# A change to a kernel

A Trainium2 kernel in raw Bass. Each change is traced through the code before it is run; then its result is given, and at the end why.

## The inputs

From the reference program:

~~~python
kernel_name = 'mk_gps_d2_gnn_r16_a80ff8'
~~~

The reference program's inputs, by name, type and shape:

~~~text
x: float32 [6250, 256]
src: int32 [100000]
dst: int32 [100000]
edge_weight: float32 [100000]
L0_gnn_w1: float32 [256, 256]
L0_gnn_gamma1: float32 [256]
L0_gnn_beta1: float32 [256]
L0_gnn_w2: float32 [256, 256]
L0_gnn_eps_weight: float32 [1]
L0_gnn_gamma_h: float32 [256]
L0_gnn_beta_h: float32 [256]
L0_mix_wq: float32 [256, 256]
L0_mix_bq: float32 [256]
L0_mix_wk: float32 [256, 256]
L0_mix_bk: float32 [256]
L0_mix_wv: float32 [256, 256]
L0_mix_bv: float32 [256]
L0_mix_wo: float32 [256, 256]
L0_mix_bo: float32 [256]
L0_ffn_router_w: float32 [32, 256]
L0_ffn_router_b: float32 [32]
L0_ffn_W1: float32 [32, 256, 64]
L0_ffn_b1: float32 [32, 64]
L0_ffn_W2: float32 [32, 64, 256]
L0_ffn_b2: float32 [32, 256]
L1_gnn_W1: float32 [256, 256]
L1_gnn_b1: float32 [256]
L1_gnn_W2: float32 [256, 256]
L1_gnn_b2: float32 [256]
L1_mix_W_qk: float32 [2, 256, 256]
L1_mix_b_qk: float32 [2, 256]
L1_mix_W_v: float32 [256, 256]
L1_mix_b_v: float32 [256]
L1_mix_gamma: float32 [256]
L1_mix_beta: float32 [256]
L1_ffn_W_fx: float32 [256, 512]
L1_ffn_b_fx: float32 [512]
L1_ffn_W_x: float32 [256, 512]
L1_ffn_b_x: float32 [512]
L1_ffn_W_slice: float32 [64, 64]
L1_ffn_b_slice: float32 [64]
L1_ffn_W_q: float32 [64, 64]
L1_ffn_W_k: float32 [64, 64]
L1_ffn_W_v: float32 [64, 64]
L1_ffn_W_out: float32 [512, 256]
L1_ffn_b_out: float32 [256]
L1_ffn_temperature: float32 [1, 8, 1, 1]
~~~

## The kernel

This version passes the check below. Parts that the changes do not touch are left out, as marked.

~~~python
from contextlib import ExitStack
import concourse.bass as bass
from concourse import mybir
F32 = mybir.dt.float32
I32 = mybir.dt.int32
BF16 = mybir.dt.bfloat16
ALU = mybir.AluOpType
ACT = mybir.ActivationFunctionType
AX = mybir.AxisListType
N, E, D = 6250, 100000, 256
P = 128
C = D // P
BODY = 2 * P
FULL = N // BODY
LAST = N - FULL * BODY
NTILE = 2 * FULL + 1
# ... lines 17 to 33 left out
def wait(eng, sem, value, gate=None):
    if isinstance(value, int):
        if value > 0:
            eng.wait_ge(sem, value)
        return
    eng.wait_ge(sem, value)
    if gate is not None:
        eng.sem_inc(gate, 1)
# ... lines 42 to 45 left out
def rows(ap, i, tiles, width=None):
    if len(tiles) == 2:
        return ap[bass.ds(i * BODY, BODY), :].rearrange("(j p) d -> p j d", p=P)
    return ap[FULL * BODY:N, :].rearrange("(j p) d -> p j d", j=1)
def bcast_rows(ap, n):
    return bass.AP(tensor=ap.tensor, offset=ap.offset, ap=[[0, P], [1, n]])
class Kit:
    pass
class Stage:
# ... lines 55 to 64 left out
                def _(pool):
                    for s in self.sems:
                        pool.sem_clear(s)
        self.ctx.close()
    def sem(self, name):
        if name in POOL_DMA:
            return self.pool_dma(name)
        s = self.ctx.enter_context(self.nc.semaphore(name + self.tag))
        self.sems.append(s)
        return s
    def pool_dma(self, name):
        return self.kit.ctx.enter_context(self.nc.semaphore(name + self.tag))
    def sb(self, name, shape, dt=F32):
        return self.ctx.enter_context(self.nc.sbuf_tensor(name + self.tag, shape, dt))
def pe_turn(kit, eng, bank, src, tiles, done):
    for j, w in enumerate(tiles):
        for c in range(C):
            ins = eng.transpose(bank[:, c * BODY + j * P:c * BODY + j * P + w],
                                src[0:w, j, c * P:(c + 1) * P], kit.ident[0:w, 0:w])
    ins.then_inc(done, 1)
def halves(ap):
    return ap.rearrange("p (c n) -> p c n", c=C)
# ... lines 87 to 90 left out
        self.first, self.last = n == 0, n == FULL
        self.tiles = (LAST,) if self.last else (P, P)
        self.w, self.k, self.wt = self.tiles[0], len(self.tiles), sum(self.tiles)
def pipeline(eng, *steps):
    for p in range(FULL + 1 + max(lag for _, lag in steps)):
        for step, lag in steps:
            if 0 <= p - lag <= FULL:
                step(Unit(p - lag))
def free(eng, sem, u, step=1, gate=None):
    wait(eng, sem, (u.n - (SLOTS - 1)) * step, gate)
class Slots:
    def __init__(self, st, name, shape, dt=F32, dma=None):
# ... lines 103 to 109 left out
    def load(self, eng, u, src):
        eng.dma_start(self.part(u), rows(src, u.n, u.tiles)).then_inc(self.sem[u.j], 16)
# ... lines 112 to 120 left out
class PipedNorm:
    def __init__(self, st, tag, src, width=D, dma="pool", xn=None):
# ... lines 123 to 127 left out
        self.xn = xn if xn is not None else Slots(st, f"pxn{tag}", [P, 2, width], dma=dma)
# ... lines 129 to 131 left out
    def moments(self, dve, u):
# ... lines 133 to 144 left out
        free(pool, self.xn_done, u, gate=gate)
        pool.tensor_tensor(self.rs[u][0:u.w, 0:u.k], self.ve[u][0:u.w, 0:u.k], self.k.mhalf[0:u.w, 0:u.k], ALU.pow).then_inc(self.rs_done, 1)
    def normalise(self, dve, u):
# ... lines 148 to 154 left out
def stage_setup(nc, kit, a, d):
    k = kit
    with Stage(nc, kit) as st:
# ... lines 158 to 168 left out
        step = st.sem("step")
# ... lines 170 to 174 left out
            def _(sp):
                full, rest = E // GE, E % GE
                even = full - full % 16
                sp.wait_ge(mset, 1)
                for to, name in ((epad_i[:, 0, :], "src"), (epad_i[:, 1, :], "dst"), (eew[:], "edge_weight")):
                    for g, n, w in ((0, even, GE), (even, full - even, GE), (full, 1, rest)):
                        sp.dma_start(to[g:g + n, 0:w].rearrange("g (c e) -> g c e", c=(16 if n == 1 else 1)),
                                     a[name][g * GE:g * GE + n * w].rearrange("(g c e) -> g c e", g=n, c=(16 if n == 1 else 1))).then_inc(eld, 16)
                sp.wait_ge(eld, EDGE_LOADS)
                sp.dma_start(d.dst.rearrange("(g e) -> g e", e=GE), epad_i[0:NG, 1, :]).then_inc(eld, 16)
                sp.wait_ge(eld, EDGE_LOADS + 16)
            @block.scalar
            def _(act):
                def load(dst, src):
                    act.dma_start(dst, src, allow_slow_non_contiguous=True).then_inc(wld, 16)
                    nload[0] += 1
# ... lines 191 to 321 left out
def stage_front(nc, kit, a, d):
    k = kit
    with Stage(nc, kit) as st:
        x = Slots(st, "x", [P, 2, D], dma="sp")
        xnT = Slots(st, "xnT", [P, C, BODY])
# ... lines 327 to 330 left out
        one_done, turned, xnT_done, key_psum, z_done, e_done, kf_done, sum_done, gsp, gpool = (
            st.sem(n) for n in "one_done turned xnT_done key_psum z_done e_done kf_done sum_done gsp gpool".split())
        with nc.Block() as block:
            @block.sync
            def _(sp):
                def load(u):
                    free(sp, nm.xn_done, u, gate=gsp)
                    x.load(sp, u, a["x"])
                pipeline(sp, (load, 0))
            @block.gpsimd
            def _(pool):
                def store(u):
                    wait(pool, nm.xn_done, u.n + 1, gpool)
                    nm.xn.store(pool, u, d.xn, D)
                pipeline(pool, (lambda u: nm.root(pool, u, gpool), 0), (store, 1))
                nm.xn.all_sent(pool)
            @block.vector
            def _(dve):
                for b in nm.xn.buf:
                    dve.memset(b[:, :, D:D + 1], 1.0).then_inc(one_done, 1)
                def moments(u):
                    x.landed(dve, u)
                    nm.moments(dve, u)
                def normalise(u):
# ... lines 355 to 357 left out
                def add_bias(u):
# ... lines 359 to 369 left out
            def _(act):
                def copy_xnT(u):
# ... lines 372 to 375 left out
                def exp(u):
# ... lines 377 to 382 left out
            def _(pe):
                pe.wait_ge(one_done, SLOTS)
                def turn(u):
# ... lines 386 to 395 left out
                def keys(u):
# ... lines 397 to 456 left out
class Side:
    XN = 3
    longest, follows = 1, False
    def __init__(self, st, a, d):
        self.st, self.k, self.a, self.d = st, st.kit, a, d
        self.xnT = st.sb("side_xnT", [P, C, P])
        self.loaded = [st.sem(f"side_loaded{j}") for j in range(self.XN)]
        self.turned, self.xnT_done = st.sem("side_turned"), st.sem("side_xnT_done")
        self.sp, self.act, self.dve, self.pe = (self.move, 0), {2: [(self.copy_xnT, 0)]}, {}, {0: [(self.turn, 0)]}
        self.make()
    def engine(self, sp=None, act=None, dve=None, pe=None):
        self.e_sp, self.e_act, self.e_dve, self.e_pe = sp, act, dve, pe
# ... lines 469 to 472 left out
    def turn(self, i, w):
# ... lines 474 to 478 left out
        ins.then_inc(self.turned, 1)
    def copy_xnT(self, i, w):
        act = self.e_act
        wait(act, self.turned, i + 1)
        wait(act, self.xnT_read, i)
        act.activation(self.xnT[:, :, 0:w], chunks(self.k.bank[2])[:, :, 0:w], ACT.Copy).then_inc(self.xnT_done, 1)
    def sp_end(self, sp):
        pass
class LinearAttention(Side):
    def make(self):
        st = self.st
        self.loads = 2
        self.xn = [st.sb(f"side_xn{j}", [P, D]) for j in range(self.XN)]
# ... lines 492 to 497 left out
        (self.q_psum, self.e_done, self.q_done, self.nrm_psum, self.nr_done, self.qn_done, self.mix_psum,
         self.s_done, self.back, self.half, self.xm_done, self.sent) = (
            st.sem("side_" + n) for n in "q_psum e_done q_done nrm_psum nr_done qn_done mix_psum s_done back half xm_done sent".split())
# ... lines 501 to 504 left out
    def move(self, i, w):
        sp, d = self.e_sp, self.d
        wait(sp, self.xm_done, i - self.XN + 1)
        sp.dma_start(self.xn[self.slot(i)][0:w, :], tile_rows(d.xn, i, w)).then_inc(self.loaded[self.slot(i)], 16)
        sp.dma_start(self.x[self.slot(i)][0:w, :], tile_rows(self.a["x"], i, w)).then_inc(self.loaded[self.slot(i)], 16)
# ... lines 510 to 512 left out
        sp, d, w = self.e_sp, self.d, width(i)
# ... lines 514 to 519 left out
    def query(self, i, w):
        pe, k = self.e_pe, self.k
        wait(pe, self.xnT_done, i + 1)
# ... lines 523 to 527 left out
    def exp(self, i, w):
# ... lines 529 to 548 left out
    def normalise(self, i, w):
# ... lines 550 to 555 left out
        dve.tensor_tensor(q[:, :, 0:w], q[:, :, 0:w], self.nr[:, :, 0:w], ALU.mult).then_inc(self.qn_done, 1)
# ... lines 557 to 564 left out
    def add_bias(self, i, w):
        act, k = self.e_act, self.k
# ... lines 567 to 571 left out
    def turn_back(self, i, w):
        pe, k = self.e_pe, self.k
        wait(pe, self.s_done, i + 1)
        wait(pe, self.half, i)
        for c in range(C):
            ins = pe.transpose(k.bank[6][0:w, c * P:(c + 1) * P], self.s[:, c, 0:w], k.ident[:])
        ins.then_inc(self.back, 1)
    def sum(self, i, w):
        dve, k, j = self.e_dve, self.k, self.slot(i)
        wait(dve, self.back, i + 1)
        self.has_loaded(dve, i)
        wait(dve, self.sent, 16 * i)
        dve.tensor_tensor(self.xm[0:w, :], k.bank[6][0:w, 0:D], self.x[j][0:w, :], ALU.add).then_inc(self.half, 1)
        wait(dve, self.half, i + 1)
        dve.tensor_tensor(self.xm[0:w, :], self.xm[0:w, :], self.xn[j][0:w, :], ALU.add).then_inc(self.xm_done, 1)
# ... lines 587 to 592 stand in the diff
        self.d = d
        self.xn = [st.sb(f"side_xn{j}", [P, 2, D + 1]) for j in range(self.XN)]
        self.loaded = [st.sem(f"side_loaded{j}") for j in range(self.XN)]
        self.xnT = st.sb("side_xnT", [P, C, BODY])
        self.z = st.sb("side_z", [P, 2, D])
        self.h = [chunks(k.wq0[:, c, :]) for c in range(C)]
        self.t = [st.sb(f"side_t{j}", [P, D]) for j in range(self.T)]
        self.stored = [st.sem(f"side_stored{j}") for j in range(self.T)]
        self.A, self.AT, self.qb, self.lam = k.m0, k.wg1, k.ks, st.sb("lam", [P, C, D])
        self.mean_var, self.lam_stat = st.sb("lam_mv", [P, C, 2]), st.sb("lam_stat", [P, C, 6])
        self.rsum, self.dev, self.scl, self.shf = (st.sb("lam_" + n, [P, C]) for n in "rsum dev scl shf".split())
# ... lines 604 to 617 stand in the diff
    def engine(self, sp=None, act=None, dve=None, pe=None):
        self.e_sp, self.e_act, self.e_dve, self.e_pe = sp, act, dve, pe
        if dve is not None:
            for t in self.xn:
# ... lines 622 to 633 stand in the diff
        sp, w = self.e_sp, width(i)
        sp.wait_ge(self.t_done, i + 1)
        sp.dma_start(tile_rows(self.d.t2, i, w), self.t[i % self.T][0:w, :]).then_inc(self.stored[i % self.T], 16)
    def sp_end(self, sp):
        for i in range(NTILE - self.SENT, NTILE):
# ... lines 639 to 663 stand in the diff
                ins = pe.matmul(k.bank[3][0:w, j * D:(j + 1) * D], self.xnT[:, c, j * P:j * P + w], k.wkv1[:, c, 0:D], start=(c == 0), stop=(c == C - 1))
        ins.then_inc(self.k_psum, 1)
    def add_bias(self, u, _):
        if u >= self.KEYS:
            return
        dve, k, tiles = self.e_dve, self.k, self.tiles(u)
# ... lines 670 to 675 stand in the diff
        if u >= self.KEYS:
            return
        act, tiles = self.e_act, self.tiles(u)
        z = self.z[0:tiles[0], 0:len(tiles), :]
        wait(act, self.z_done, u + 1)
        act.activation(z, z, ACT.Exp).then_inc(self.e_done, 1)
    def sum(self, u, _):
        if u >= self.KEYS:
            return
# ... lines 685 to 695 stand in the diff
        at = slice(i * P, i * P + w)
        wait(dve, self.t_psum, i - 1)
        dve.tensor_tensor(self.h[i % 2][:, :, 0:w], k.accT[:, :, at], over_halves(k.dinv[:, at], w), ALU.mult).then_inc(self.scaled, 1)
    def relu(self, i, w):
        act, k, h = self.e_act, self.k, self.h[i % 2]
# ... lines 701 to 704 left out
    def product(self, i, w):
        pe, k = self.e_pe, self.k
        wait(pe, self.h_done, i + 1)
        wait(pe, self.own_done, i)
        for c in range(C):
            ins = pe.matmul(k.bank[6][0:w, 0:D], self.h[i % 2][:, c, 0:w], k.wg2[:, c, :], start=(c == 0), stop=(c == C - 1))
        ins.then_inc(self.t_psum, 1)
    def scale_t(self, i, w):
        act, k = self.e_act, self.k
        wait(act, self.t_psum, i + 1)
        wait(act, self.stored[i % self.T], 16 * (i // self.T))
        wait(act, self.t_turned, i - self.T + 1)
        act.activation(self.t[i % self.T][0:w, :], k.bank[6][0:w, 0:D], ACT.Copy, scale=k.wdeg[0:w, i:i + 1]).then_inc(self.t_done, 1)
    def turn_t(self, i, w):
        pe, k = self.e_pe, self.k
        wait(pe, self.t_done, i + 1)
        for c in range(C):
            ins = pe.transpose(k.bank[6][:, c * P:c * P + w], self.t[i % self.T][0:w, c * P:(c + 1) * P], k.ident[0:w, 0:w])
        ins.then_inc(self.t_turned, 1)
    def own(self, i, w):
        dve, k = self.e_dve, self.k
        wait(dve, self.t_turned, i + 1)
        dve.tensor_copy(k.accT[:, :, i * P:i * P + w], chunks(k.bank[6])[:, :, 0:w]).then_inc(self.own_done, 1)
    def vec(self, ins):
        self.n_vec += 1
        ins.then_inc(self.lam_vec, 1)
        self.e_dve.wait_ge(self.lam_vec, self.n_vec)
    def divide(self):
        dve, k = self.e_dve, self.k
        self.n_vec = 0
        dve.wait_ge(self.summed, self.KEYS)
        for c in range(C):
            self.vec(dve.reciprocal(self.rsum[:, c:c + 1], k.bank[4 + c][:, D:D + 1]))
            self.vec(dve.tensor_scalar(self.A[:, c, :], k.bank[4 + c][:, 0:D], self.rsum[:, c:c + 1], None, ALU.mult))
# ... lines 739 to 745 stand in the diff
        ins.then_inc(self.a_turned, 1)
    def copy_AT(self):
        dve, k = self.e_dve, self.k
        dve.wait_ge(self.a_turned, 1)
        for o in range(C):
            ins = dve.tensor_copy(self.AT[:, o, :], k.bank[2 + o][:, 0:D])
        self.vec(ins)
    def values(self):
        pe, k = self.e_pe, self.k
        pe.wait_ge(self.lam_vec, 5)
        for c in range(C):
            for o in range(C):
                ins = pe.matmul(k.bank[4 + c][:, 0:D], self.AT[:, o, c * P:(c + 1) * P], k.wkv1[:, o, D:2 * D], start=(o == 0), stop=(o == C - 1))
        ins.then_inc(self.lam_psum, 1)
    def moments(self):
        dve, k = self.e_dve, self.k
        dve.wait_ge(self.lam_psum, 1)
        for c in range(C):
            self.vec(dve.tensor_tensor(self.lam[:, c, :], k.bank[4 + c][:, 0:D], k.bkv1[:, D:2 * D], ALU.add))
            self.vec(dve.bn_stats(self.lam_stat[:, c, :], self.lam[:, c, :]))
            self.vec(dve.bn_aggr(self.mean_var[:, c, :], self.lam_stat[:, c, :]))
    def deviation(self):
# ... lines 768 to 770 left out
    def normalise(self):
# ... lines 772 to 780 left out
    def queries(self):
# ... lines 782 to 795 left out
class Slices:
    XN, LG, SENT = 4, 4, 7
    longest, follows = 5, True
    def __init__(self, st, a, d):
        k = self.k = st.kit
        self.d = d
        self.xn = [st.sb(f"side_xn{j}", [P, D]) for j in range(self.XN)]
        self.x = [st.sb(f"side_x{j}", [P, D]) for j in range(self.XN)]
        self.loaded = [st.sem(f"side_loaded{j}") for j in range(self.XN)]
        self.xnT = k.ks[:]
# ... lines 806 to 812 left out
        self.mx = [st.sb(f"side_mx{j}", [P, HEADS]) for j in range(2)]
        self.tot = st.sb("side_tot", [P, HEADS])
        (self.scaled, self.h_done, self.turned2, self.xnT_done, self.mixed, self.x3_half, self.x3_done, self.stat_done, self.mv_done, self.sd_done, self.rs_done,
         self.xn3_done, self.turned3, self.xnT3_done, self.lg_psum, self.lg_done, self.mx_done, self.sub_done, self.e_done,
         self.tot_done, self.sw_done, self.summed, self.sw_turned, self.swT_done) = (
            st.sem("side_" + n) for n in ("scaled h_done turned2 xnT_done mixed x3_half x3_done stat_done mv_done sd_done rs_done "
# ... lines 819 to 823 left out
    def engine(self, sp=None, act=None, dve=None, pe=None):
        self.e_sp, self.e_act, self.e_dve, self.e_pe = sp, act, dve, pe
    def has_loaded(self, eng, i):
        eng.wait_ge(self.loaded[i % self.XN], 32 * (i // self.XN + 1))
# ... lines 828 to 833 left out
    def move(self, i, w):
        sp, d, j = self.e_sp, self.d, i % self.XN
        wait(sp, self.x3_done, i - self.XN + 1)
        sp.dma_start(self.xn[j][0:w, :], tile_rows(d.xn, i, w)).then_inc(self.loaded[j], 16)
        sp.dma_start(self.x[j][0:w, :], tile_rows(d.x2, i, w)).then_inc(self.loaded[j], 16)
# ... lines 839 to 841 left out
        sp, w = self.e_sp, width(i)
# ... lines 843 to 849 left out
    def scale(self, i, w):
# ... lines 851 to 854 left out
    def relu(self, i, w):
# ... lines 856 to 901 left out
    def normalise(self, i, w):
# ... lines 903 to 928 left out
    def below_max(self, i, w):
        dve, k, lg, mx = self.e_dve, self.k, self.lg[i % self.LG], self.mx[i % 2]
# ... lines 931 to 938 left out
    def exp(self, i, w):
# ... lines 940 to 951 left out
    def sums(self, i, w):
        pe, k, lg = self.e_pe, self.k, self.lg[i % self.LG]
        wait(pe, self.sw_done, i + 1)
        last = i == NTILE - 1
# ... lines 956 to 972 left out
def stage_aggregate(nc, kit, a, d, table, side_of, count=False):
# ... lines 974 to 977 left out
    with Stage(nc, kit) as st:
# ... lines 979 to 991 left out
        gsp, gact, gpool, fetched = st.sem("gsp"), st.sem("gact"), st.sem("gpool"), st.pool_dma("fetched")
# ... lines 993 to 1097 left out
        ma, mb = m[0][:, 0, :], m[1][:, 0, :]
# ... lines 1099 to 1196 left out
            def _(sp):
                side.engine(sp=sp)
                def general(eng):
                    general_sp(eng)
                    main_sp(eng)
                either(sp, main_sp, general)
                side.sp_end(sp)
            @block.gpsimd
            def _(pool):
                either(pool, main_pool, general_pool)
            @block.scalar
            def _(act):
                side.engine(act=act)
                def general(eng):
                    general_act(eng)
                    sides(side.act)
                either(act, main_act, general)
            @block.vector
            def _(dve):
                side.engine(dve=dve)
                either(dve, main_dve, general_dve)
            @block.tensor
            def _(pe):
                side.engine(pe=pe)
                either(pe, main_pe, general_pe)
def coefficients(nc, st, kit, stats, gamma, beta, scale, shift, tag):
    mv = st.sb("bmv" + tag, [P, C, 2])
    sd = st.sb("bsd" + tag, [P, C])
    s1, s2, s3 = st.sem("bm" + tag), st.sem("bs" + tag), st.sem("bc" + tag)
# ... lines 1226 to 1240 left out
        def _(act):
            act.wait_ge(s1, 1)
            act.activation(sd[:], mv[:, :, 1], ACT.Sqrt, bias=kit.eps[:]).then_inc(s2, 1)
# ... lines 1244 to 1246 left out
def stage_gnn_first(nc, kit, a, d):
    k = kit
    with Stage(nc, kit) as st:
# ... lines 1250 to 1264 left out
        with nc.Block() as block:
            @block.sync
            def _(sp):
                def first(dst, src):
                    sp.dma_start(dst, src, allow_slow_non_contiguous=True).then_inc(wfirst, 16)
                def load(dst, src):
                    sp.dma_start(dst, src, allow_slow_non_contiguous=True).then_inc(wld, 16)
                    nload[0] += 1
# ... lines 1273 to 1393 left out
def stage_gnn_second(nc, kit, a, d):
    k = kit
    with Stage(nc, kit) as st:
# ... lines 1397 to 1399 left out
        h_done, u_done, kept, stat_done, spread = (st.sem(s) for s in ("h_done", "u_done", "kept", "stat_done", "spread"))
# ... lines 1401 to 1403 left out
            def _(sp):
                for i in range(NBLK):
                    at, w = block_of(i)
                    wait(sp, kept, i - 1)
                    sp.dma_start(nb[i % 2][:, 0:w], bcast_rows(d.deg[1, at:at + w], w)).then_inc(n_loaded[i % 2], 16)
                    if i == 1:
                        sp.dma_start(k.dinv[:, 0:N], bcast_rows(d.deg[0, 0:N], N)).then_inc(spread, 16)
                sp.wait_ge(spread, 16)
            @block.scalar
            def _(act):
                for i in range(NBLK):
                    at, w = block_of(i)
                    wait(act, u_done, i - 1)
                    for c in range(C):
                        ins = act.activation(hT[i % 2][:, c, 0:w], k.accT[:, c, at:at + w], ACT.Relu, bias=k.t1[:, c:c + 1], scale=k.s1[:, c:c + 1])
                    ins.then_inc(h_done, 1)
# ... lines 1420 to 1436 left out
            def _(pe):
                for i in range(NBLK):
                    at, w = block_of(i)
                    wait(pe, h_done, i + 1)
                    wait(pe, kept, i - 1)
                    for o in range(C):
                        for c in range(C):
                            ins = pe.matmul(k.bank[2 * (i % 2) + o][:, 0:w], k.w2T[:, c, o * P:(o + 1) * P], hT[i % 2][:, c, 0:w], start=(c == 0), stop=(c == C - 1))
                    ins.then_inc(u_done, 1)
# ... lines 1446 to 1471 left out
def stage_route(nc, kit, a, d):
    k = kit
    LASTT = NTILE - 1
    with Stage(nc, kit) as st:
# ... lines 1476 to 1482 left out
        with Stage(nc, kit) as sr:
# ... lines 1484 to 1486 left out
            xnT = Slots(sr, "xnT", [P, C, BODY])
            lgall = sr.sb("lgall", wide)
            eq = sr.sb("eq", wide)
            mx = sr.sb("mx", [P, NTILE])
            first = sr.sb("first", [P, NTILE])
# ... lines 1492 to 1495 left out
            ones = sr.sb("ones_h", [P, P], BF16)
# ... lines 1497 to 1504 left out
            r_done, back, x1_done, turned, xnT_done, lg_psum, lg_done, ranked, one_done, placed, counted, slot_done, numbered, tab_done, tab_turned, widened = (
                sr.sem(n) for n in "r_done back x1_done turned xnT_done lg_psum lg_done ranked one_done placed counted slot_done numbered tab_done tab_turned widened".split())
            gpool = sr.sem("gpool")
# ... lines 1508 to 1516 left out
            with nc.Block() as block:
                @block.sync
                def _(sp):
                    def load(u):
                        free(sp, x1_done, u)
                        xm.load(sp, u, d.xm)
# ... lines 1523 to 1544 left out
                def _(act):
                    def relu(u):
# ... lines 1547 to 1550 left out
                    def copy_xnT(u):
# ... lines 1552 to 1634 left out
                def _(pe):
# ... lines 1636 to 1642 left out
                    def turn(u):
# ... lines 1644 to 1676 left out
def stage_experts(nc, kit, a, d, one, rank, tstart, tails):
# ... lines 1678 to 1680 left out
    with Stage(nc, kit) as st:
# ... lines 1682 to 1694 left out
        padded, turned, xT_done, hid, h_done, out_psum, y_done = (st.sem(n) for n in "padded turned xT_done hid h_done out_psum y_done".split())
        pages = d.xs.rearrange("(n p) d -> n p d", p=P)
        def tiles(eng, *steps):
            for p in range(SORTED + max(lag for _, lag in steps)):
                for step, lag in steps:
                    if 0 <= p - lag < SORTED:
                        step(p - lag)
        with nc.Block() as block:
            @block.gpsimd
            def _(pool):
                def load(t):
                    r = t % DEEP
                    tails.landed(pool, t)
                    wait(pool, turned, t - DEEP + 1)
                    x = pool.value_load(k.tile_page[0:1, t:t + 1], min_val=0, max_val=EXPERTS * REGION - 1)
                    pool.dma_start(xt[r][:], pages[bass.ds(x, 1), :, :].rearrange("a p d -> p (a d)")).then_inc(x_loaded[r], 16)
                tiles(pool, (load, 0))
                for j in range(DEEP):
                    pool.wait_ge(x_loaded[j], 16 * (SORTED // DEEP))
            @block.sync
            def _(sp):
                sp.wait_ge(padded, 2 * DEEP)
                def load(t):
                    r = t % DEEP
                    wait(sp, out_psum, t - DEEP + 1)
                    e = sp.value_load(k.tile_expert[0:1, t:t + 1], min_val=0, max_val=EXPERTS - 1)
                    sp.dma_start(w1[r][:, 0:H2 + 1], a["expert_in"][bass.ds(e, 1), :, :].rearrange("a p h -> p (a h)")).then_inc(w_loaded[r], 16)
                    sp.dma_start(w2[r][0:HID + 1, :], a["expert_out"][bass.ds(e, 1), :, :].rearrange("a h d -> h (a d)")).then_inc(v_loaded[r], 16)
                tiles(sp, (load, 0))
            @block.tensor
            def _(pe):
                pe.wait_ge(padded, 2 * DEEP + 2)
                def turn(t):
# ... lines 1728 to 1732 left out
                    ins.then_inc(turned, 1)
# ... lines 1734 to 1749 left out
            def _(dve):
# ... lines 1751 to 1756 left out
                def copy_xT(t):
                    wait(dve, turned, t + 1)
                    wait(dve, hid, t - 1)
                    dve.tensor_copy(xT[t % 2][:], chunks(k.bank[t % 2])).then_inc(xT_done, 1)
                def index(t):
                    wide = [P, NTILE, EXPERTS]
                    if t == 40:
                        dve.tensor_tensor(mine[:], one[:], tstart[:].rearrange("p (a e) -> p a e", a=1).to_broadcast(wide), ALU.mult).then_inc(mine_done, 1)
                    if t == 42:
                        dve.wait_ge(mine_done, 1)
                        dve.tensor_reduce(start[:], mine[:], AX.X, ALU.add).then_inc(start_done, 1)
# ... lines 1768 to 1789 left out
def stage_second_front(nc, kit, a, d):
    k = kit
    with Stage(nc, kit) as st:
        x1 = Slots(st, "x1", [P, 2, D], dma="sp")
        x2 = Slots(st, "x2", [P, 2, D], dma="sp")
# ... lines 1795 to 1804 stand in the diff
                def load(u):
                    free(sp, x2_done, u, gate=gsp)
                    x1.load(sp, u, d.x1)
                def store_x2(u):
                    wait(sp, x2_done, u.n + 1, gsp)
                    x2.store(sp, u, d.x2)
                def store_xn(u):
                    wait(sp, nm.xn_done, u.n + 1, gsp)
                    nm.xn.store(sp, u, d.xn)
                def store_t(u):
                    wait(sp, t_done, u.n + 1, gsp)
                    t.store(sp, u, d.t1)
                pipeline(sp, (load, 0), (store_x2, 3), (store_xn, 4), (store_t, 5))
                t.all_sent(sp)
                x2.all_sent(sp)
                nm.xn.all_sent(sp)
            @block.gpsimd
            def _(pool):
                def gather(u):
                    free(pool, x2_done, u, gate=gpool)
                    for j, w in enumerate(u.tiles):
                        pool.indirect_dma_start(y[j][u][0:w, :], None, d.ys, bass.IndirectOffsetOnAxis(ap=k.slot_i[0:w, 2 * u.n + j:2 * u.n + j + 1], axis=0)).then_inc(y[j].sem[u.j], 16)
                pipeline(pool, (gather, 0), (lambda u: nm.root(pool, u, gpool), 2))
            @block.vector
            def _(dve):
                def add_experts(u):
                    x1.landed(dve, u)
                    x2.sent(dve, u)
                    free(dve, nm.xn_done, u)
                    for j, w in enumerate(u.tiles):
                        y[j].landed(dve, u)
                        ins = dve.tensor_tensor(x2[u][0:w, j, :], x1[u][0:w, j, :], y[j][u][0:w, :], ALU.add)
                    ins.then_inc(x2_done, 1)
                    wait(dve, x2_done, u.n + 1)
                    nm.moments(dve, u)
                def normalise(u):
# ... lines 1841 to 1855 stand in the diff
                    act.activation(k.accT[:, :, bass.ds(u.n * BODY, u.wt)], halves(k.bank[3][:])[:, :, 0:u.wt], ACT.Copy).then_inc(own_done, 1)
                def scale(u):
                    t.sent(act, u)
                    free(act, t_turned, u)
                    wait(act, t_psum, u.n + 1, gact)
                    for j, w in enumerate(u.tiles):
                        ins = act.activation(t[u][0:w, j, :], k.bank[1][0:w, j * D:(j + 1) * D], ACT.Copy, scale=k.wdeg[0:w, bass.ds(u.n * 2 + j, 1)])
                    ins.then_inc(t_done, 1)
                pipeline(act, (copy_xnT, 3), (own, 5), (scale, 4))
            @block.tensor
            def _(pe):
                def turn(u):
                    wait(pe, nm.xn_done, u.n + 1)
                    wait(pe, xnT_done, u.n)
                    pe_turn(k, pe, k.bank[0], nm.xn[u], u.tiles, turned)
                def products(u):
                    wait(pe, xnT_done, u.n + 1)
                    wait(pe, t_done, u.n)
                    for j, w in enumerate(u.tiles):
# ... lines 1875 to 1911 stand in the diff
    NC4 = HS // P
    with Stage(nc, kit) as st:
        Tt = st.sb("Tt", [P, NC4, D + 1])
        T = st.sb("T", [P, C, HS])
        norm = st.sb("norm", [1, HS])
        t_read, t_turned, t_out = st.sem("t_read"), st.sem("t_turned"), st.sem("t_out")
        with nc.Block() as block:
            @block.vector
            def _(dve):
                for c in range(NC4):
                    dve.tensor_copy(Tt[:, c, 0:D], k.bank[3 + c // 2][:, c % 2 * D:(c % 2 + 1) * D])
                dve.tensor_copy(Tt[:, :, D], k.bank[5][:, 0:NC4]).then_inc(t_read, 1)
                dve.wait_ge(t_turned, 1)
                for c in range(C):
                    dve.tensor_copy(T[:, c, :], k.bank[c][:])
                dve.tensor_copy(norm[:], k.bank[2][0:1, :]).then_inc(t_out, 1)
            @block.tensor
            def _(pe):
                pe.wait_ge(t_read, 1)
                for c in range(NC4):
                    for o in range(C):
                        pe.transpose(k.bank[o][:, c * P:(c + 1) * P], Tt[:, c, o * P:(o + 1) * P], k.ident[:])
                    ins = pe.transpose(k.bank[2][0:1, c * P:(c + 1) * P], Tt[:, c, D:D + 1], k.ident[:])
                ins.then_inc(t_turned, 1)
# ... lines 1936 to 1940 left out
        (raw_psum, tok_done, qkv_psum, qk_done, v_done, att_psum, max_done, sub_done, exp_done, tot_done,
         att_turned, atT_done, o_psum, oT_done, m_psum, m_done, moved) = (
            st.sem(n) for n in ("raw_psum tok_done qkv_psum qk_done v_done att_psum max_done sub_done exp_done tot_done "
# ... lines 1944 to 1949 left out
        with nc.Block() as block:
# ... lines 1951 to 1983 left out
            def _(dve):
                dve.wait_ge(raw_psum, 1)
                dve.tensor_scalar(rn[:], by_head(b[1]), 1e-5, None, ALU.add).then_inc(max_done, 1)
                dve.wait_ge(max_done, 1)
                dve.reciprocal(rn[:], rn[:]).then_inc(max_done, 1)
                dve.wait_ge(max_done, 2)
                dve.tensor_tensor(tokT[:], by_head(b[0]), rn[:], ALU.mult).then_inc(tok_done, 1)
# ... lines 1991 to 1993 left out
                dve.tensor_reduce(peak[:], by_head(b[5]), AX.X, ALU.max).then_inc(max_done, 1)
                dve.wait_ge(max_done, 3)
                dve.tensor_tensor(at[:], by_head(b[5]), each(peak), ALU.subtract).then_inc(sub_done, 1)
                dve.wait_ge(exp_done, 1)
                dve.tensor_reduce(tot[:], at[:], AX.X, ALU.add).then_inc(tot_done, 1)
# ... lines 1999 to 2013 left out
            def _(act):
                act.wait_ge(qkv_psum, 2)
                act.activation(kT[:], by_head(b[3]), ACT.Copy).then_inc(qk_done, 1)
                act.wait_ge(qkv_psum, 3)
                act.activation(vv[:], by_head(b[4]), ACT.Copy).then_inc(v_done, 1)
                act.wait_ge(sub_done, 1)
                act.activation(at[:], at[:], ACT.Exp, scale=SDIM ** -0.5).then_inc(exp_done, 1)
            @block.sync
            def _(sp):
                sp.wait_ge(m_done, 1)
                sp.dma_start(k.mout[SLICES:2 * SLICES, :, :], odd[:]).then_inc(moved, 16)
                sp.wait_ge(moved, 16)
def stage_out(nc, kit, a, d, out):
# ... lines 2027 to 2029 left out
    with Stage(nc, kit) as st:
        swT = Slots(st, "swT", [P, 2, HS], dma="sp")
        y = Slots(st, "y", [P, 2, D], dma="pool")
        y_psum, a_done, y_done, gpool = (st.sem(n) for n in "y_psum a_done y_done gpool".split())
        with nc.Block() as block:
            @block.sync
            def _(sp):
                def load(u):
                    free(sp, y_psum, u)
                    at = u.n * BODY
                    if u.last:
                        cut = lambda t: t.rearrange("p (q n) -> p q n", n=P)[:, :, 0:LAST]
                        sp.dma_start(cut(swT[u][:, 0, :]), cut(d.swT[at:at + P, :])).then_inc(swT.sem[u.j], 16)
                    else:
                        sp.dma_start(swT[u][:], d.swT[at:at + BODY, :].rearrange("(j p) n -> p j n", p=P)).then_inc(swT.sem[u.j], 16)
                pipeline(sp, (load, 0))
            @block.gpsimd
            def _(pool):
                def store(u):
                    wait(pool, y_done, u.n + 1, gpool)
                    y.store(pool, u, out)
                pipeline(pool, (store, 0))
                y.all_sent(pool)
# ... lines 2053 to 2067 left out
            def _(pe):
                def product(u):
                    swT.landed(pe, u)
                    wait(pe, a_done, u.n - 3)
                    for j, w in enumerate(u.tiles):
                        for c in range(NC4):
                            ins = pe.matmul(k.bank[4 + u.n % 4][0:w, j * D:(j + 1) * D], swT[u][:, j, c * P:c * P + w], k.mout[:, c, :], start=(c == 0), stop=(c == NC4 - 1))
                    ins.then_inc(y_psum, 1)
                pipeline(pe, (product, 0))
# ... lines 2077 to 2081 left out
        def sb(name, shape, dt=F32):
            return ctx.enter_context(nc.sbuf_tensor(name, shape, dt))
        def dram(name, shape, dt=F32):
            return nc.dram_tensor("d_" + name, shape, dt).ap()
        k.bank = [ctx.enter_context(nc.psum_tensor(f"bank{b}", [P, 512], F32)) for b in range(8)]
        d.xn = dram("xn", [N, D])
# ... lines 2088 to 2098 left out
        k.ident = sb("ident", [P, P])
        k.tri = sb("tri", [P, P])
        k.hmask = sb("hmask", [P, P])
        k.ones = sb("ones", [P, P])
# ... lines 2103 to 2124 left out
        k.s1 = sb("s1", [P, C])
        k.t1 = sb("t1", [P, C])
        k.s2 = sb("s2", [P, C])
# ... lines 2128 to 2145 left out
        stage_aggregate(nc, k, a, d, d.xn, LinearAttention, count=True)
# ... lines 2147 to 2149 left out
        k.wkv1 = sb("wkv1", [P, C, 2 * D])
# ... lines 2151 to 2157 left out
        k.bkv1 = sb("bkv1", [P, 2 * D])
        k.bxs = sb("bxs", [P, 2 * D])
        k.bk1row = sb("bk1row", [P, D])
# ... lines 2161 to 2168 left out
        k.bk1c = sb("bk1c", [P, C])
# ... lines 2170 to 2203 left out
~~~

## The check

Each version is built for the chip and then run in the instruction-level simulator with its race detector on. The run must end, and the outputs must be finite and agree with the reference within bounds. A version can fail by a data race, a semaphore race, a deadlock, NaN or inf, wrong values, a read of memory that it has not written, or a refusal by the build. The simulator fills memory that was never written with NaN and refuses most reads of bytes that still belong to an earlier tile.

## Change 1, to the kernel above

~~~diff
--- before.py
+++ after.py
@@ -587,6 +587,7 @@
 class Between:
     XN, T, SENT = 3, 3, 5
     KEYS = FULL + 1
+    FIRST = KEYS // 2 + 2
     longest, follows = 4, True
     def __init__(self, st, a, d):
         k = self.k = st.kit
@@ -604,14 +605,23 @@
         (self.one, self.turned, self.xnT_done, self.k_psum, self.z_done, self.e_done, self.summed,
          self.scaled, self.h_done, self.t_psum, self.t_done, self.t_turned, self.own_done) = (
             st.sem("side_" + n) for n in "one turned xnT_done k_psum z_done e_done summed scaled h_done t_psum t_done t_turned own_done".split())
+        self.kmax = st.sb("kmax", [P, C, self.KEYS])
+        self.mx, self.mb = st.sb("mx", [P, C]), st.sb("mb", [P, C, P])
+        self.key_psum, self.max_done, self.mx_done, self.mb_done, self.mb_psum, self.shift_done = (
+            st.sem("side_" + n) for n in "key_psum max_done mx_done mb_done mb_psum shift_done".split())
         self.lam_vec, self.a_turned, self.lam_psum, self.dev_done, self.mq_psum = (
             st.sem(n) for n in "lam_vec a_turned lam_psum dev_done mq_psum".split())
-        end = self.KEYS + 1
-        self.pe = {0: [(self.turn, 0)], 2: [(self.turn_t, 3), (self.once(end + 2, self.turn_A), 0), (self.once(end + 4, self.values), 0), (self.once(end + 7, self.queries), 0)],
-                   4: [(self.keys, 0)], 6: [(self.sum, 1)], 10: [(self.product, 2)]}
-        self.act = {0: [(self.scale_t, 3)], 2: [(self.copy_xnT, 0)], 3: [(self.once(end + 5, self.deviation), 0)], 6: [(self.relu, 2)], 13: [(self.exp, 0)]}
-        self.dve = {(0, "b"): [(self.scale, 2), (self.own, 3)],
-                    (1, "a"): [(self.add_bias, 0), (self.once(end + 1, self.divide), 0), (self.once(end + 3, self.copy_AT), 0), (self.once(end + 4, self.moments), 0),
+        first = self.FIRST
+        end = first + self.KEYS + 1
+        self.pe = {0: [(self.max_turn(0), 0), (self.turn, first)],
+                   2: [(self.turn_t, 3), (self.once(end + 2, self.turn_A), 0), (self.once(end + 4, self.values), 0), (self.once(end + 7, self.queries), 0)],
+                   4: [(self.max_keys(0), 0), (self.keys, first)], 6: [(self.sum, first + 1)], 8: [(self.max_turn(1), 0)],
+                   10: [(self.product, 2), (self.once(first - 1, self.spread), 0)], 12: [(self.max_keys(1), 0)]}
+        self.act = {0: [(self.scale_t, 3)], 2: [(self.max_copy(0), 0), (self.copy_xnT, first)], 3: [(self.once(end + 5, self.deviation), 0)], 6: [(self.relu, 2)],
+                    10: [(self.max_copy(1), 0)], 13: [(self.exp, first)]}
+        self.dve = {(0, "a"): [(self.greatest(1), 1), (self.once(first - 1, self.greatest_of_all), 0), (self.once(first, self.shift), 0)],
+                    (0, "b"): [(self.scale, 2), (self.own, 3)],
+                    (1, "a"): [(self.greatest(0), 0), (self.add_bias, first), (self.once(end + 1, self.divide), 0), (self.once(end + 3, self.copy_AT), 0), (self.once(end + 4, self.moments), 0),
                                (self.once(end + 6, self.normalise), 0), (self.once(end + 8, self.copy_mq), 0)]}
     def once(self, at, step):
         return lambda i, w: step() if i == at else None
@@ -622,12 +632,20 @@
                 dve.memset(t[:, :, D:D + 1], 1.0).then_inc(self.one, 1)
     def tiles(self, u):
         return (P, P) if u < FULL else (LAST,)
+    def load(self, n):
+        sp, j, u, before = self.e_sp, n % self.XN, n % self.KEYS, n - self.XN
+        tiles = self.tiles(u)
+        if before >= self.KEYS:
+            wait(sp, self.summed, before - self.KEYS + 1)
+        else:
+            wait(sp, self.turned, before + 1)
+        sp.dma_start(self.xn[j][0:tiles[0], 0:len(tiles), 0:D], rows(self.d.xn, u, tiles)).then_inc(self.loaded[j], 16)
     def move(self, i, w):
-        sp, d = self.e_sp, self.d
-        if i < self.KEYS:
-            tiles, j = self.tiles(i), i % self.XN
-            wait(sp, self.summed, i - self.XN + 1)
-            sp.dma_start(self.xn[j][0:tiles[0], 0:len(tiles), 0:D], rows(d.xn, i, tiles)).then_inc(self.loaded[j], 16)
+        for n in (2 * i, 2 * i + 1):
+            if n < self.KEYS:
+                self.load(n)
+        if 0 <= i - self.FIRST + 1 < self.KEYS:
+            self.load(self.KEYS + i - self.FIRST + 1)
         if i >= self.SENT:
             self.send(i - self.SENT)
     def send(self, i):
@@ -639,25 +657,80 @@
             self.send(i)
         for j in range(self.T):
             sp.wait_ge(self.stored[j], 16 * ((NTILE - 1 - j) // self.T + 1))
+    def turn_unit(self, n, u):
+        pe, k = self.e_pe, self.k
+        pe.wait_ge(self.loaded[n % self.XN], 16 * (n // self.XN + 1))
+        wait(pe, self.xnT_done, n)
+        pe_turn(k, pe, k.bank[2], self.xn[n % self.XN], self.tiles(u), self.turned)
+    def copy_unit(self, n, u):
+        act, size = self.e_act, sum(self.tiles(u))
+        wait(act, self.turned, n + 1)
+        act.activation(self.xnT[:, :, 0:size], halves(self.k.bank[2][:])[:, :, 0:size], ACT.Copy).then_inc(self.xnT_done, 1)
+    def max_turn(self, h):
+        return lambda i, w: self.turn_unit(2 * i + h, 2 * i + h) if 2 * i + h < self.KEYS else None
+    def max_copy(self, h):
+        def step(i, w):
+            u = 2 * i + h
+            if u < self.KEYS:
+                wait(self.e_act, self.key_psum, u)
+                self.copy_unit(u, u)
+        return step
+    def max_keys(self, h):
+        def step(i, w):
+            u = 2 * i + h
+            if u >= self.KEYS:
+                return
+            pe, k, n = self.e_pe, self.k, sum(self.tiles(u))
+            wait(pe, self.xnT_done, u + 1)
+            wait(pe, self.max_done, u)
+            for o in range(C):
+                for c in range(C):
+                    ins = pe.matmul(k.bank[3][:, o * BODY:o * BODY + n], k.wkv1[:, c, o * P:(o + 1) * P], self.xnT[:, c, 0:n], start=(c == 0), stop=(c == C - 1))
+            ins.then_inc(self.key_psum, 1)
+        return step
+    def greatest(self, h):
+        def step(i, w):
+            u = 2 * i + h
+            if u >= self.KEYS:
+                return
+            dve, n = self.e_dve, sum(self.tiles(u))
+            wait(dve, self.key_psum, u + 1)
+            dve.tensor_reduce(self.kmax[:, :, u:u + 1], halves(self.k.bank[3][:])[:, :, 0:n], AX.X, ALU.max).then_inc(self.max_done, 1)
+        return step
+    def greatest_of_all(self):
+        dve, k = self.e_dve, self.k
+        dve.wait_ge(self.max_done, self.KEYS)
+        dve.tensor_reduce(self.mx[:], self.kmax[:], AX.X, ALU.max).then_inc(self.mx_done, 1)
+        dve.wait_ge(self.mx_done, 1)
+        dve.tensor_tensor(self.mx[:], self.mx[:], k.bk1c[:], ALU.add).then_inc(self.mx_done, 1)
+        dve.wait_ge(self.mx_done, 2)
+        for c in range(C):
+            ins = dve.tensor_scalar(self.mb[:, c, :], k.ones[:], self.mx[:, c:c + 1], None, ALU.mult)
+        ins.then_inc(self.mb_done, 1)
+    def spread(self):
+        pe, k = self.e_pe, self.k
+        pe.wait_ge(self.mb_done, 1)
+        for c in range(C):
+            ins = pe.matmul(k.bank[4][:, c * P:(c + 1) * P], self.mb[:, c, :], k.ident[:], start=True, stop=True)
+        ins.then_inc(self.mb_psum, 1)
+    def shift(self):
+        dve, k = self.e_dve, self.k
+        dve.wait_ge(self.mb_psum, 1)
+        dve.tensor_tensor(k.bkv1[:, 0:D], k.bk1row[:], k.bank[4][:, 0:D], ALU.subtract).then_inc(self.shift_done, 1)
     def turn(self, u, _):
-        if u >= self.KEYS:
-            return
-        pe, k = self.e_pe, self.k
-        pe.wait_ge(self.loaded[u % self.XN], 16 * (u // self.XN + 1))
-        wait(pe, self.xnT_done, u)
-        pe_turn(k, pe, k.bank[2], self.xn[u % self.XN], self.tiles(u), self.turned)
+        if u < self.KEYS:
+            self.turn_unit(self.KEYS + u, u)
     def copy_xnT(self, u, _):
-        if u >= self.KEYS:
-            return
-        act, n = self.e_act, sum(self.tiles(u))
-        wait(act, self.turned, u + 1)
-        wait(act, self.k_psum, u)
-        act.activation(self.xnT[:, :, 0:n], halves(self.k.bank[2][:])[:, :, 0:n], ACT.Copy).then_inc(self.xnT_done, 1)
+        if u < self.KEYS:
+            wait(self.e_act, self.key_psum, self.KEYS)
+            wait(self.e_act, self.k_psum, u)
+            self.copy_unit(self.KEYS + u, u)
     def keys(self, u, _):
         if u >= self.KEYS:
             return
         pe, k = self.e_pe, self.k
-        wait(pe, self.xnT_done, u + 1)
+        wait(pe, self.xnT_done, self.KEYS + u + 1)
+        wait(pe, self.max_done, self.KEYS)
         wait(pe, self.z_done, u)
         for j, w in enumerate(self.tiles(u)):
             for c in range(C):
@@ -670,6 +743,7 @@
         w, n = tiles[0], len(tiles)
         wait(dve, self.k_psum, u + 1)
         wait(dve, self.summed, u)
+        dve.wait_ge(self.shift_done, 1)
         dve.tensor_tensor(self.z[0:w, 0:n, :], k.bank[3][0:w, 0:n * D].rearrange("p (j d) -> p j d", d=D),
                           k.bkv1[0:w, 0:D].rearrange("p (a d) -> p a d", a=1).to_broadcast([w, n, D]), ALU.add).then_inc(self.z_done, 1)
     def exp(self, u, _):
@@ -685,11 +759,12 @@
         pe, k = self.e_pe, self.k
         if u == 0:
             pe.wait_ge(self.one, self.XN)
+            pe.wait_ge(self.shift_done, 1)
         wait(pe, self.e_done, u + 1)
         last = u == self.KEYS - 1
         for j, w in enumerate(self.tiles(u)):
             for c in range(C):
-                ins = pe.matmul(k.bank[4 + c][:, 0:D + 1], self.z[0:w, j, c * P:(c + 1) * P], self.xn[u % self.XN][0:w, j, :], start=(u == 0 and j == 0), stop=last)
+                ins = pe.matmul(k.bank[4 + c][:, 0:D + 1], self.z[0:w, j, c * P:(c + 1) * P], self.xn[(self.KEYS + u) % self.XN][0:w, j, :], start=(u == 0 and j == 0), stop=last)
         ins.then_inc(self.summed, 1)
     def scale(self, i, w):
         dve, k = self.e_dve, self.k
@@ -739,7 +814,7 @@
     def turn_A(self):
         pe, k = self.e_pe, self.k
         pe.wait_ge(self.lam_vec, 4)
-        pe.wait_ge(self.xnT_done, self.KEYS)
+        pe.wait_ge(self.xnT_done, 2 * self.KEYS)
         for c in range(C):
             for o in range(C):
                 ins = pe.transpose(k.bank[2 + o][:, c * P:(c + 1) * P], self.A[:, c, o * P:(o + 1) * P], k.ident[:])
@@ -1795,10 +1870,9 @@
         y = [Slots(st, f"y{j}_", [P, D], dma="pool") for j in range(2)]
         xnT = Slots(st, "xnT", [P, C, BODY])
         t = Slots(st, "t", [P, 2, D], dma="sp")
-        kmax = st.sb("kmax", [P, C, FULL + 1])
         nm = PipedNorm(st, "e", x2, dma="sp")
-        x2_done, turned, xnT_done, t_psum, t_done, t_turned, own_done, key_psum, max_done, gsp, gpool, gact, gdve = (
-            st.sem(n) for n in "x2_done turned xnT_done t_psum t_done t_turned own_done key_psum max_done gsp gpool gact gdve".split())
+        x2_done, turned, xnT_done, t_psum, t_done, t_turned, own_done, gsp, gpool, gact = (
+            st.sem(n) for n in "x2_done turned xnT_done t_psum t_done t_turned own_done gsp gpool gact".split())
         with nc.Block() as block:
             @block.sync
             def _(sp):
@@ -1841,15 +1915,12 @@
                     free(dve, turned, u)
                     nm.xn.sent(dve, u)
                     nm.normalise(dve, u)
-                def greatest(u):
-                    wait(dve, key_psum, u.n + 1, gdve)
-                    dve.tensor_reduce(kmax[:, :, bass.ds(u.n, 1)], halves(k.bank[2][:])[:, :, 0:u.wt], AX.X, ALU.max).then_inc(max_done, 1)
-                pipeline(dve, (normalise, 3), (greatest, 5), (add_experts, 2))
+                pipeline(dve, (normalise, 3), (add_experts, 2))
             @block.scalar
             def _(act):
                 def copy_xnT(u):
                     wait(act, turned, u.n + 1)
-                    free(act, key_psum, u)
+                    free(act, t_psum, u)
                     act.activation(xnT[u][:, :, 0:u.wt], halves(k.bank[0][:])[:, :, 0:u.wt], ACT.Copy).then_inc(xnT_done, 1)
                 def own(u):
                     wait(act, t_turned, u.n + 1)
@@ -1875,37 +1946,11 @@
                         for c in range(C):
                             ins = pe.matmul(k.bank[1][0:w, j * D:(j + 1) * D], xnT[u][:, c, j * P:j * P + w], k.wg1[:, c, :], start=(c == 0), stop=(c == C - 1))
                     ins.then_inc(t_psum, 1)
-                    wait(pe, max_done, u.n)
-                    for o in range(C):
-                        for c in range(C):
-                            ins = pe.matmul(k.bank[2][:, o * BODY:o * BODY + u.wt], k.wkv1[:, c, o * P:(o + 1) * P], xnT[u][:, c, 0:u.wt], start=(c == 0), stop=(c == C - 1))
-                    ins.then_inc(key_psum, 1)
                 def turn_t(u):
                     wait(pe, t_done, u.n + 1)
                     wait(pe, own_done, u.n)
                     pe_turn(k, pe, k.bank[3], t[u], u.tiles, t_turned)
                 pipeline(pe, (turn, 3), (turn_t, 5), (products, 4))
-        mx = st.sb("mx", [P, C])
-        mb = st.sb("mb", [P, C, P])
-        s1, s2 = st.sem("s1"), st.sem("s2")
-        with nc.Block() as block:
-            @block.vector
-            def _(dve):
-                dve.tensor_reduce(mx[:], kmax[:], AX.X, ALU.max).then_inc(s1, 1)
-                dve.wait_ge(s1, 1)
-                dve.tensor_tensor(mx[:], mx[:], k.bk1c[:], ALU.add).then_inc(s1, 1)
-                dve.wait_ge(s1, 2)
-                for c in range(C):
-                    ins = dve.tensor_scalar(mb[:, c, :], k.ones[:], mx[:, c:c + 1], None, ALU.mult)
-                ins.then_inc(s1, 1)
-                dve.wait_ge(s2, 1)
-                dve.tensor_tensor(k.bkv1[:, 0:D], k.bk1row[:], k.bank[0][:, 0:D], ALU.subtract).then_inc(s1, 1)
-            @block.tensor
-            def _(pe):
-                pe.wait_ge(s1, 3)
-                for c in range(C):
-                    ins = pe.matmul(k.bank[0][:, c * P:(c + 1) * P], mb[:, c, :], k.ident[:], start=True, stop=True)
-                ins.then_inc(s2, 1)
 def stage_heads(nc, kit, a, d):
     k = kit
     HS = HEADS * SLICES
~~~

### Trace

**Step 1. Hunks in order.**
- `FIRST = KEYS // 2 + 2`. With N=6250: FULL=24, LAST=106, NTILE=49, KEYS=25, FIRST=14.
- `Between.__init__`: new buffers `kmax` [P,2,25], `mx`, `mb`; six new semaphores; `end` moves from 26 to 40; new slots in `pe`, `act`, `dve`.
- `load`/`move`: 50 unit loads into `xn[n % 3]`.
- `turn_unit`, `copy_unit`, `max_*`, `greatest*`, `spread`, `shift`: banks 2, 3, 4, `xnT`, `bkv1`.
- `turn`, `copy_xnT`, `keys`: counts offset by KEYS.
- `add_bias` and `sum` wait for `shift_done`; `sum` reads `xn[(KEYS + u) % XN]`.
- `turn_A` waits for `xnT_done` 50.
- `stage_second_front`: `kmax`, key products, `greatest` and the trailing block go; `copy_xnT` frees on `t_psum`.

**Step 2. Loads.** `move(i)` loads 2i and 2i+1 below 25, so i=0..12 covers n=0..24. Then `KEYS + i - 13` gives n=25 at i=13 and n=49 at i=37. Each n occurs once, in order. Slot count for n=25: slot 1, earlier n=1,4,...,22 are 8 loads, so the ninth brings 144; `16 * (25 // 3 + 1)` = 144. For n=49: slot 1, 17th load, 272, which matches. The increments for one slot cannot overlap, since load n waits for a turn or sum of n-3, which itself waited for the full count.

**Step 3. Is a slot overwritten while read?** Pass one is read only by `turn_unit`. Load n waits `turned` n-2, the count after unit n-3. For n=27, before=24 and `turned` 25. For n=28, before=25 is the first unit that `sum` also reads; the wait is `summed` 1. For n=49, before=46, `summed` 22, and sum(21) reads slot 46%3=1, the slot being replaced. A completed sum implies the turn through `e_done`, `z_done`, `k_psum` and `xnT_done`. Column D is written only by the memsets, outside `0:D`, and `sum` waits `one`.

**Step 4. Bank 2 and `xnT` in pass one.** Unit 2i+h: turn waits `xnT_done` n, so bank 2 has been copied. The copy waits `turned` n+1 and `key_psum` u, so the previous product has finished with `xnT`. Trip i=0: turn 0, copy 0, keys 0, turn 1 (wait 1), copy 1 (turned 2, key_psum 1), keys 1. Trip i=12: unit 24, size 106; h=1 gives 25 and every step returns. ACT and PE agree in order: PE positions 0, 4, 8, 12 and ACT positions 2, 10.

**Step 5. Bank 3 in pass one.** `max_keys` waits `max_done` u, `greatest` waits `key_psum` u+1. greatest(0) for unit 2i is at (1,"a") of step i; greatest(1) for 2i+1 is at (0,"a") of step i+1 through lag 1. Thus the DVE order is 0, 1, 2, ..., 23 at i=12 (0,"a"), 24 at i=12 (1,"a"). `max_done` counts units correctly. The two o groups share one bank, but o=0 closes before o=1 starts, so the cleared bits of `start` hurt nothing: 256 columns each, 512 in total, one bank.

**Step 6. Does position 12 on PE create a cycle?** It waits for DVE (1,"a") of the same step, which waits for PE position 4. The DVE main work before (1,"a") is in omitted lines; whether that work needs PE past position 12 cannot be read. ACT position 13, `exp`, already depends on DVE (1,"a") of its own step in the passing version, which shows only that this point is served within the step. Residual risk stays here. The same goes for whether the main loop serves `(0, "a")`, PE 8 and 12, and ACT 10: the driver lines are left out.

**Step 7. Maximum, spread, shift.** At i=13 (0,"a") DVE waits `max_done` 25, already issued on DVE at i=12. Reduce to [P,2], wait 1, add `bk1c`, wait 2, then `mb`: each same-engine dependence has a semaphore, which the Trainium skill's vector page requires. PE spreads at i=13 position 10 after `mb_done`. The product is sum over k of mb[k,m]·I[k,n] = mx[n], on every row: correct orientation. DVE `shift` is at i=14 (0,"a"). No step of `Between` on DVE in between waits on something behind the spread: PE does not depend on i=14 to reach it.

**Step 8. Bank 4 and `bkv1`.** The spread writes bank 4 columns 0:256; `shift` reads after `mb_psum`; `sum` u=0 waits `shift_done` before its `start` matmul. `add_bias` is at (1,"a") of i=14, after `shift` in DVE order, and waits too. `bkv1[:, D:2D]` for `moments` is untouched. Sources `bk1row`, `bk1c`, `ones`, `ident`, `wkv1` live in `k`, and the removed code read them before this stage, so they were filled by then. None of the `Between` aliases (`m0`, `wg1`, `ks`, `wq0`) covers them.

**Step 9. Pass two.** turn(u) at i=14+u waits loaded and `xnT_done` 25+u; copy waits `key_psum` 25, `k_psum` u, `turned` 26+u; keys waits `xnT_done` 26+u, `max_done` 25 for bank 3, and `z_done` u. First u=0 at i=14: 25, 25, 26. Last u=24 at i=38: `xnT_done` 50. sum(24) runs at i=39. The KEYS+u offsets match the 25 first-pass increments.

**Step 10. SP blocking.** At step i, load of u=i-13 needs sum(i-16), which PE does at step i-1. sum there needs exp(i-16), ACT step i-2. `scale_t(t)` at step t+3 needs the send of t-3 from SP step t+2, which needs PE step t+1. Nothing returns to a later step. Pass one at SP step i needs PE position 0 of step i-1. The SP waits are one step tighter than before; if the omitted driver moves SP ahead of its main loads, this remains the place to doubt.

**Step 11. Tail.** end=40: divide 41, turn_A 42, copy_AT 43, values and moments 44, deviation 45, normalise 46, queries 47, copy_mq 48. The last index is NTILE-1=48, so lag-0 calls still reach it. `divide` waits `summed` 25, issued at i=39. `turn_A` overwrites banks 2 and 3 after `xnT_done` 50 and `lam_vec` 4, which follows the last `add_bias` on DVE through `summed`. `vec` counts are unaffected by the new steps, which use other semaphores.

**Step 12. Second front.** `xnT[u]` is now read only by the bank 1 products; `t_psum` increments on their last matmul, so freeing on it covers the only reader. No printed line still names `key_psum`, `max_done` or `gdve` there. Bank 0 remains guarded by `xnT_done`. The block that changed `bkv1` has its replacement in step 7, so the subtraction happens once.

**Step 13. Space.** Growth is 200+8+1024 bytes per partition plus padding; the total cannot be formed from the printed lines. Names carry the stage tag. Six semaphores are small against the 256 on the core, of which some are reserved.

**Step 14. Forecast.** Every count and bank handover printed closes. The riskiest new access is the spread's write to bank 4 beside the sum accumulation, closed by `pe.wait_ge(self.shift_done, 1)`. What remains is a deadlock through the unseen interleaving, above space. A pass is expected.

Verdict before the run: it passes the check (chance of passing: 82 in 100).

### Result

The version passed the check. It also gave the right result on a Trainium2 chip.

## Why change 1 passed

A near version failed with a data race:

~~~text
RaceCondition: Single-core race (core 0)
READ(side_xn0_10) without proper synchronization with prior op WRITE(side_xn0_10) that updates side_loaded0_10 to 160, but this READ only waited on side_loaded0_10 >= 144 since its last clear or decrement (49 increments before that are not counted). The prior op is SDMA packets on HWDGE queue of SP (qSPDynamicHW) engines 0,1,2,3,4,5,6,7,8,9,10,11,12,13,14,15 (#582 on engine 0).
[cut]
~~~

From that version to this one:

~~~diff
--- before.py
+++ after.py
@@ -765,5 +765,5 @@
         for j, w in enumerate(self.tiles(u)):
             for c in range(C):
-                ins = pe.matmul(k.bank[4 + c][:, 0:D + 1], self.z[0:w, j, c * P:(c + 1) * P], self.xn[u % self.XN][0:w, j, :], start=(u == 0 and j == 0), stop=last)
+                ins = pe.matmul(k.bank[4 + c][:, 0:D + 1], self.z[0:w, j, c * P:(c + 1) * P], self.xn[(self.KEYS + u) % self.XN][0:w, j, :], start=(u == 0 and j == 0), stop=last)
         ins.then_inc(self.summed, 1)
     def scale(self, i, w):
~~~

The easiest place to break was the slot that `sum` reads. `load` now numbers 50 loads and uses slot `n % self.XN`, with 25 of them in each pass. Unit u of the second pass is load 25+u, so it lies in slot (25+u) % 3, which is never u % 3.

`self.xn[(self.KEYS + u) % self.XN]` reads that slot. The `summed` wait in `load` then protects it: load 28 reuses slot 1 only after `sum` of unit 0, which reads load 25 there. `turn_unit` waited for load 25 at 144, and `sum` follows it through the chain of copy, keys, bias and exp.

The near version read `self.xn[u % self.XN]`. Its message says that slot 0's write to 160 met a read ordered only to 144. Slot 0 receives loads 0, 3, ..., 24, nine of them, so 144 is load 24 and 160 is load 27. The reader is likely `sum` of unit 0 at step 15. Load 27 waits only for `turned` 25, and unit 2's turn, the wait for 160, comes at step 16.

The ordering rule comes from the message; the slot arithmetic comes from the code. Had the near version run on, it would also have paired keys with another unit's rows (not run).

The trace in hindsight. Step 3 decided it, with step 2's counts: it ties load 49 to `sum(21)` through slot 46 % 3 = 1, and step 1 quotes the index that the near version lacked. 

Steps 6 and 10 left a possible deadlock to the omitted driver lines; the run ended, so the interleaving serves the new positions. Step 13 could not form the space total; the build accepted it. Step 14 named the bank 4 spread as the riskiest access; the near version broke at the `xn` slot instead, which the trace had checked.

To carry over. When a second pass over the same units continues the load count of a slot ring, check that every reader indexes by the continued count. With 25 units and 3 slots the unit number alone names another slot, and the waits on reuse no longer cover the read.
